# A change to a kernel

A Trainium2 kernel in raw Bass. Each change is traced through the code before it is run; then its result is given, and at the end why.

## The inputs

From the reference program:

~~~python
kernel_name = 'mk_flamingo_gated_d2_seqx_r4_414dc5'
~~~

The reference program's inputs, by name, type and shape:

~~~text
x: float32 [8, 112, 256]
ctx_768: float32 [8, 375, 192]
g_xattn: float32 [2]
g_ffn: float32 [2]
L0_xattn_Wq: float32 [256, 256]
L0_xattn_bq: float32 [256]
L0_xattn_Wk: float32 [192, 256]
L0_xattn_bk: float32 [256]
L0_xattn_Wv: float32 [192, 256]
L0_xattn_bv: float32 [256]
L0_xattn_Wo: float32 [256, 256]
L0_xattn_bo: float32 [256]
L0_ffn_ln_gamma: float32 [256]
L0_ffn_ln_beta: float32 [256]
L0_ffn_abel_w: float32 [256, 256]
L0_ffn_abel_b: float32 [256]
L0_ffn_moe_gate_w: float32 [256, 8]
L0_ffn_moe_gate_b: float32 [8]
L0_ffn_ew1: float32 [8, 256, 512]
L0_ffn_eb1: float32 [8, 512]
L0_ffn_ew2: float32 [8, 512, 256]
L0_ffn_eb2: float32 [8, 256]
L0_ffn_gens: float32 [3, 256, 256]
L0_ffn_gc_w: float32 [512, 1]
L0_ffn_gc_b: float32 [1]
L1_xattn_Wq: float32 [256, 1024]
L1_xattn_Wk: float32 [192, 1024]
L1_xattn_Wv: float32 [192, 1024]
L1_xattn_Wo: float32 [1024, 256]
L1_xattn_bo: float32 [256]
L1_xattn_q_down: float32 [256, 32]
L1_xattn_q_up: float32 [32, 1024]
L1_xattn_q_alpha: float32 [1]
L1_xattn_k_down: float32 [192, 32]
L1_xattn_k_up: float32 [32, 1024]
L1_xattn_k_alpha: float32 [1]
L1_xattn_v_down: float32 [192, 32]
L1_xattn_v_up: float32 [32, 1024]
L1_xattn_v_alpha: float32 [1]
L1_xattn_o_down: float32 [1024, 32]
L1_xattn_o_up: float32 [32, 256]
L1_xattn_o_alpha: float32 [1]
L1_xattn_Wk_ipa: float32 [192, 1024]
L1_xattn_Wv_ipa: float32 [192, 1024]
L1_ffn_Wg_s: float32 [512, 256]
L1_ffn_Wu_s: float32 [512, 256]
L1_ffn_Wd_s: float32 [256, 512]
L1_ffn_Wg: float32 [8, 512, 256]
L1_ffn_Wu: float32 [8, 512, 256]
L1_ffn_Wd: float32 [8, 256, 512]
L1_ffn_Wr: float32 [8, 256]
L1_ffn_rb: float32 [8]
~~~

## The kernel

This version passes the check below. Parts that the changes do not touch are left out, as marked.

~~~python
from contextlib import ExitStack
import concourse.bass as bass
from concourse import mybir
F32 = mybir.dt.float32
F16 = mybir.dt.float16
U32 = mybir.dt.uint32
ALU = mybir.AluOpType
ACT = mybir.ActivationFunctionType
AX = mybir.AxisListType
B, S, C = 8, 112, 256
KV, CKV = 375, 192
H = 16
KC = CKV // 2
CHUNK = 125
NCH = KV // CHUNK
T = B * S
HT = T // 2
E = 8
FF = 512
NM = FF // 128
WS = 64.0
CLAMP = 10000.0
EPS = 1e-5
IPA = 4
ORG = KV - IPA
RANK = 32
HS = 16.0
OS = 16.0
SQ, DEG = 2, 8
PARTS = ((0, 0), (0, 1), (1, 0))
ROW = {}
_at = 0
for _n, _l in (("bq", C), ("bo0", C), ("abel_b", C), ("gate_b", E), ("bo1", C), ("rb", E)):
    ROW[_n] = (_at, _l)
    _at += _l
ROWS = _at
PA0 = {"Wq": (0, C), "Wo": (2 * C, C), "abel": (4 * C, C), "gate": (6 * C, E), "router1": (6 * C + 2 * E, E)}
# ... lines 38 to 43 stand in the diff
    def __init__(self, index, dim):
        self.index, self.dim = index, dim
        self.width = H * dim
        self.tiles = self.width // 128
        self.qt = min(4, self.tiles)
        self.per_tile = 128 // dim
# ... lines 50 to 58 left out
        if index == 0:
            at = {0: 0, 1: 1, 2: 2, 3: 6, 4: 8, 5: 10}
            out_at = {0: 4, 1: 7}
        else:
            at = {n: n for n in range(len(self.front))}
            at = {n: min(15, n) for n in range(len(self.front))}
            out_at = {0: 4, 1: 5, 2: 8}
        self.steps = [[] for _ in range(H)]
        for n, u in enumerate(self.front):
            self.steps[at[n]].append(("front", u))
        for n, u in enumerate(self.out):
# ... lines 70 to 80 left out
def build(nc, a, out):
    ctx = ExitStack()
    with ctx:
# ... lines 84 to 90 left out
        xT = sb("xT", [128, 2, 2, T], F16)
        cT = sb("cT", [KC + 1, 2, 2, B * KV], F16)
        ST = sb("ST", [128, 2, STAGE_N])
        W0 = sb("W0", [128, 2, PA0_N], F16)
        WKV0 = sb("WKV0", [KC + 1, 2, 4 * C], F16)
        RW = sb("RW", [1, 2, ROWS], F16)
        W1 = sb("W1", [128, 2, 8 * 1024], F16)
        qz = sb("qz", [128, 2, 2, H, S], F16)
        KT = sb("KT", [128, 12288], F16)
        V = sb("V", [128, 2, 2, NCH, 1024], F16)
        WI1 = KT[0:KC, 0:8192].rearrange("p (q n) -> p q n", q=2)
        flat = ST[:, :, :].rearrange("p a n -> p (a n)")
        P_ = flat[0:S, 0:2 * KV].rearrange("p (a n) -> p a n", a=2)
        SC = flat[0:S, 768:768 + 2 * KV].rearrange("p (a n) -> p a n", a=2)
        OB = flat[0:S, 1536:1536 + 1024]
        PT = flat[0:CHUNK, 2560:2560 + 2 * NCH * S].bitcast(F16)\
            .rearrange("p (a q c n) -> p a q c n", a=2, q=2, c=NCH)
        OT = flat[:, 3328:3328 + 8 * S].bitcast(F16).rearrange("p (q t n) -> p q t n", q=2, t=8)
        qu = flat[:, 4352:4352 + 4 * S].bitcast(F16).rearrange("p (a q t n) -> p a q t n", a=2, q=2, t=2)
        mask = sb("mask", [128, 8], F16)
        qflat = qz[:, :, :, :, :].rearrange("p a q h n -> p (a q h n)")
        hf = qflat[:, 0:8 * HT].bitcast(F32).rearrange("p (a n) -> p a n", a=HB)
        sg = qflat[:, 8 * HT:16 * HT].bitcast(F32).rearrange("p (a n) -> p a n", a=HB)
        identf = sb("identf", [128, 128])
        ones16 = sb("ones16", [1, 512], F16)
        os16 = sb("os16", [1, S], F16)
# ... lines 117 to 134 left out
        wdT = sb("wdT", [E, 2, T], F16)
# ... lines 136 to 138 left out
        KI = sb("KI", [128, 2, 8, B * IPA], F16)
        zi = sb("zi", [S, 3, H, IPA])
        pn = sb("pn", [S, 2, H, IPA])
        si = sb("si", [S, 3, H])
        eb2 = sb("eb2", [E, 2, C], F16)
        zz = sb("zz", [S, 3, B])
        pb = [ctx.enter_context(nc.psum_tensor(f"pb{i}", [128, 512], F32)) for i in range(8)]
        SB_, TB_, OBK, GB = pb[0:2], pb[2:4], pb[4:6], pb[6:8]
        vi_dram = nc.dram_tensor("vi_scratch", [B * IPA, 2, 1024], F16).ap()
        kT = [[KT[:, (2 * p + q) * 3000:(2 * p + q + 1) * 3000].rearrange("p (t k) -> p t k", t=8)
               for q in range(2)] for p in range(2)]
        MW = KT[:, :].rearrange("p (u q n) -> p u q n", u=2, q=2)
        VF = V[:, :, :, :, :].rearrange("p a b c d -> p (a b c d)")
        HTt = VF[:, 0:2 * 2 * NM * HT].rearrange("p (u q m n) -> p u q m n", u=2, q=2, m=NM)
        AB = VF[0:S, 7168:7168 + 2 * B * C].bitcast(F32).rearrange("p (b c) -> p b c", b=B)
        junk = VF[0:S, 0:2 * B * C].bitcast(F32).rearrange("p (b c) -> p b c", b=B)
        KF = KT[:, :].rearrange("p (u n) -> p u n", u=4)
# ... lines 156 to 159 left out
        eye = sg[:, :, :].rearrange("p a b -> p (a b)")[:, 0:512]
# ... lines 161 to 168 left out
        names = """x_in small_in ident_set const_set ones_set
            tanh_done lora_scale
            chunk_lora_mm chunk_added chunk_hi chunk_lo
            ln_stats ln_aggr ln_small ln_sqrt ln_norm ln_tmm ln_thi ln_tlo
            ipa_mm ipa_hi ipa_lo ipa_stored ipa_ctx ffn mix""".split()
# ... lines 174 to 176 left out
            for n in """s_mm clip_done mx_done exp_done t_mm hi_done lo_done pv_mm g_mm g_hi g_free
                    qz_done o_rd r_done x_up ipa_patch ipa_z ipa_m ipa_e ipa_s ipa_r ipa_pn vi_in""".split():
                s[f"{n}{L}"] = sem(f"{n}{L}")
            for n in """m_in0 m_in1 m_hi m_lo u_mm u_act u_hf u_hi u_lo d_mm acc_done
                    up_sg rt_mm rt_lg rt_m8 rt_i8 rt_sm rt_wd rt_act f_mm f_act f_dve""".split():
                s[f"{n}_{L}"] = sem(f"{n}_{L}")
# ... lines 183 to 198 stand in the diff
            (1, ROWS, a["rows"], RW[:, 0, :], RW[:, 1, :], []),
            (E, C, a["eb2"], eb2[:, 0, :], eb2[:, 1, :], []),
        ]
        for k in range(2):
            for g in range(2):
# ... lines 204 to 213 stand in the diff
            lora = []
            for kt in range(kk // rows):
# ... lines 216 to 223 stand in the diff
            chunks1.append((KC, 2048, a["w1" + name], WI1[:, 0, j * 2048:(j + 1) * 2048],
                            WI1[:, 1, j * 2048:(j + 1) * 2048], []))
        chunks = chunks0 + chunks1
        lora_before = [sum(len(c[5]) for c in chunks[:n]) for n in range(len(chunks) + 1)]
        def staged(n, c0, w):
            o = (n % STAGES) * CHUNK_N + c0
            return flat[0:chunks[n][0], o:o + w]
        def chunks_sync(sp, first, last):
            for n in range(first, last):
                if n >= STAGES:
                    sp.wait_ge(s["chunk_lo"], n - STAGES + 1)
                sp.dma_start(staged(n, 0, chunks[n][1]), chunks[n][2]).then_inc(s["chunk_in"][n % STAGES], 16)
        def chunk_arrived(eng, n):
            eng.wait_ge(s["chunk_in"][n % STAGES], 16 * (n // STAGES + 1))
        def chunks_tensor(pe, first, last):
            for n in range(first, last):
                for j, (c0, w, rows, dn, up, _) in enumerate(chunks[n][5]):
                    k = lora_before[n] + j
                    if j == 0 and k == 0:
# ... lines 243 to 251 stand in the diff
                for j, (c0, w, r, dn, up, which) in enumerate(lora):
                    k = lora_before[n] + j
                    if j == 0:
                        chunk_arrived(dve, n)
                    if k == 0:
                        dve.wait_ge(s["lora_scale"], 3)
                    dve.wait_ge(s["chunk_lora_mm"], k + 1)
                    dve.scalar_tensor_tensor(staged(n, c0, w), GB[k % 2][0:rows, 0:w], lora_s[0:rows, which:which + 1],
                                             staged(n, c0, w), ALU.mult, ALU.add).then_inc(s["chunk_added"], 1)
# ... lines 261 to 267 stand in the diff
                    adds(n)
                if n + 1 < last and chunks[n][5]:
                    adds(n + 1)
                cut(n)
        def chunks_scalar(act, first, last):
            for n in range(first, last):
                rows, cols, src, hi, lo, lora = chunks[n]
                chunk_arrived(act, n)
                if lora:
                    act.wait_ge(s["chunk_added"], lora_before[n + 1])
                act.activation(hi, staged(n, 0, cols), ACT.Copy,
                               scale=WS if n not in plain else 1.0).then_inc(s["chunk_hi"], 1)
        plain = set(range(4, 8))
        NC0, NC1 = len(chunks0), len(chunks)
        def norm_vector(dve, r, src, dst):
# ... lines 283 to 304 left out
            for b in range(B):
                dve.tensor_scalar(dst[:, b, :], src[:, b, :], mv[:, b, 0:1], lnc[:, 6, b:b + 1],
                                  ALU.subtract, ALU.mult).then_inc(nn_, 1)
# ... lines 308 to 311 left out
        def turn_tensor(pe, r, src):
            for n, (k, g) in enumerate(GROUPS):
# ... lines 314 to 316 left out
                for j in range(4):
                    mm = pe.transpose(GB[i % 2][:, j * S:(j + 1) * S], src[:, 4 * g + j, k * 128:(k + 1) * 128],
                                      identf[0:S, 0:S])
                mm.then_inc(s["ln_tmm"], 1)
        def turn_scalar(act, r):
            for n, (k, g) in enumerate(GROUPS):
                i = 4 * r + n
                act.wait_ge(s["ln_tmm"], i + 1)
                act.activation(xT[:, 0, k, g * HT:(g + 1) * HT], GB[i % 2][:, 0:HT], ACT.Copy)\
                   .then_inc(s["ln_thi"], 1)
        def turn_vector(dve, r):
            for n, (k, g) in enumerate(GROUPS):
                i = 4 * r + n
                dve.wait_ge(s["ln_thi"], i + 1)
                dve.scalar_tensor_tensor(xT[:, 1, k, g * HT:(g + 1) * HT], GB[i % 2][:, 0:HT], 1.0,
                                         xT[:, 0, k, g * HT:(g + 1) * HT], ALU.mult, ALU.subtract)\
# ... lines 333 to 356 left out
        def prologue_units(L):
            found, done = [], 0
            for n, u in enumerate(L.front):
# ... lines 360 to 362 left out
        def tail_units(L):
# ... lines 364 to 366 left out
            for n, u in enumerate(L.out):
# ... lines 368 to 370 left out
        def front_done(L, bv, bs, which):
            F, U, _, _ = counts(L)
# ... lines 373 to 384 left out
        def attention_tensor(pe, L):
# ... lines 386 to 401 left out
            def unit(kind, u, n, ns, bv, bs, behind=1):
# ... lines 403 to 405 left out
                rows = KC + 1 if l == 0 else KC
                if u[0] == "q":
                    for t in range(L.qt):
                        i = 0
                        for k in range(2):
                            for qa, qb in PARTS:
                                mm = pe.matmul(bank[:, t * S:(t + 1) * S], wq(qa, k, u[1] * 4 + t),
# ... lines 413 to 415 left out
                        if l == 0:
                            for q in range(2):
                                mm = pe.matmul(bank[:, t * S:(t + 1) * S], row("bq", q)[:, t * 128:(t + 1) * 128],
                                               ones16[:, 0:S], start=False, stop=(q == 1))
                elif u[0] == "k":
                    i = 0
                    for k in range(2):
                        for qa, qb in PARTS:
                            kr = KC + (k if l == 0 else 0)
                            mm = pe.matmul(bank[:, 0:L.keys], wk(qa, k, u[1]),
                                           cT[0:kr, qb, k, bass.ds(bv * KV, L.keys)], start=(i == 0), stop=(i == 5))
                            i += 1
                elif u[0] == "v":
                    m = min(CHUNK, L.keys - u[1] * CHUNK)
                    i = 0
                    for k in range(2):
                        for qa, qb in PARTS:
                            kr = KC + (k if l == 0 else 0)
                            mm = pe.matmul(bank[0:m, 0:L.vw], cT[0:kr, qa, k, bass.ds(bv * KV + u[1] * CHUNK, m)],
                                           wv(qb, k, u[2]), start=(i == 0), stop=(i == 5))
                            i += 1
                elif u[0] == "i":
                    pe.wait_ge(g_free, front_done(L, bv, bs, "q"))
                    for h in range(H):
                        for i, (qa, qb) in enumerate(PARTS):
                            mm = pe.matmul(bank[0:S, h * IPA:(h + 1) * IPA], qz[:, bs % 2, qa, h, :],
                                           KI[:, qb, h // 2, bass.ds(bv * IPA, IPA)], start=(i == 0), stop=(i == 2))
                elif u[0] == "t":
                    if u[1] == 0:
                        pe.wait_ge(s[f"o_rd{l}"], bv + 1)
                    for j in range(L.qt):
                        c0 = (u[1] * 4 + j) * 128
                        mm = pe.transpose(bank[:, j * S:(j + 1) * S], OB[:, c0:c0 + 128], identf[0:S, 0:S])
                else:
# ... lines 450 to 455 left out
                    for q in range(2):
                        mm = pe.matmul(bank[0:S, 0:C], (os16 if l else ones16)[:, 0:S], row(f"bo{l}", q), start=False, stop=(q == 1))
                mm.then_inc(g_mm, 1)
            def scores(bv, bs, h):
# ... lines 460 to 466 left out
                for n, (qa, qb) in enumerate(PARTS):
                    mm = pe.matmul(SB_[st % 2][0:S, 0:L.keys], qz[:, bs % 2, qa, h, :],
                                   kT[bs % 2][qb][:, h // L.per_tile, 0:L.keys], start=(n == 0), stop=(n == 2))
                mm.then_inc(s[f"s_mm{l}"], 1)
            def turn(i, st):
# ... lines 472 to 474 left out
                for c in range(NCH):
                    mm = pe.transpose(TB_[st % 2][0:CHUNK, c * S:(c + 1) * S],
                                      P_[:, st % 2, c * CHUNK:(c + 1) * CHUNK], identf[0:S, 0:S])
                mm.then_inc(s[f"t_mm{l}"], 1)
            def weigh(bv, bs, h):
# ... lines 480 to 488 left out
                for c in range(NCH):
                    for qa, qb in PARTS:
                        mm = pe.matmul(psum_out(L, h), PT[:, st % 2, qa, c, :],
# ... lines 492 to 494 left out
                mm.then_inc(s[f"pv_mm{l}"], 1)
            def batch(where, bv, bs):
                todo = unit_numbers(L, where, bv, bs)
                at = {u: ns for _, kind, u, n, ns, _ in todo if kind == "out"}
# ... lines 499 to 532 left out
        def attention_scalar(act, L):
            l = L.index
            g_mm, g_hi = s[f"g_mm{l}"], s[f"g_hi{l}"]
            def unit(kind, u, n, ns, bv, bs):
# ... lines 537 to 540 left out
                if u[0] == "q" and l == 0:
                    act.activation(qu[:, bs % 2, 0, :, :], bank[:, 0:2 * S].rearrange("p (t n) -> p t n", t=2),
                                   ACT.Copy, scale=QSCALE[0]).then_inc(g_hi, 1)
# ... lines 544 to 549 left out
                elif u[0] == "k":
                    act.activation(kT[bs % 2][0][:, u[1], 0:L.keys], bank[:, 0:L.keys], ACT.Copy,
                                   scale=1.0 / WS).then_inc(g_hi, 1)
                elif u[0] == "v":
                    m = min(CHUNK, L.keys - u[1] * CHUNK)
                    act.activation(V[0:m, bs % 2, 0, u[1], u[2] * 512:u[2] * 512 + L.vw], bank[0:m, 0:L.vw],
                                   ACT.Copy, scale=1.0 / WS).then_inc(g_hi, 1)
# ... lines 557 to 571 left out
            def hi(i, st):
# ... lines 573 to 575 left out
                act.activation(PT[:, st % 2, 0, :, :], TB_[st % 2][0:CHUNK, 0:NCH * S]
                               .rearrange("p (c n) -> p c n", c=NCH), ACT.Copy).then_inc(s[f"hi_done{l}"], 1)
# ... lines 578 to 606 left out
        def attention_vector(dve, L):
# ... lines 608 to 610 left out
            def unit(kind, u, n, ns, nh, bv, bs):
# ... lines 612 to 641 left out
                else:
# ... lines 643 to 647 left out
                    dve.tensor_tensor(zi[:, 0, :, :], sc, bc(si[:, 0, :].unsqueeze(2), [S, H, IPA]),
                                      ALU.subtract).then_inc(s["ipa_z1"], 1)
# ... lines 650 to 652 left out
            def ipa_rest(bv, bs):
# ... lines 654 to 660 left out
                dve.tensor_tensor(pn[:, bs % 2, :, :], zi[:, 1, :, :], bc(si[:, 2, :].unsqueeze(2), [S, H, IPA]),
# ... lines 662 to 675 left out
            def lo(i, st):
# ... lines 677 to 694 left out
            def batch(where, bv, bs):
                todo = unit_numbers(L, where, bv, bs)
                for h in range(H):
                    maxima(bv, bs, h)
                    if bs or h >= 2:
                        lo(bv * H + h - 2, bs * H + h - 2)
# ... lines 701 to 718 left out
            for i in range(B * H - 2, B * H):
                lo(i, i)
# ... lines 721 to 723 left out
        def attention_gpsimd(pool, L):
            l = L.index
            if l == 0:
                def masks(bv, bs):
                    pool.wait_ge(s["g_free0"], front_done(L, bv, bs, "q"))
                    for q in range(2):
                        for t in range(2):
                            pool.tensor_tensor(qz[:, bs % 2, q, 8 * t:8 * t + 8, :],
                                               bc(qu[:, bs % 2, q, t, :].unsqueeze(1), [128, 8, S]),
# ... lines 733 to 741 left out
            def patches(bv, bs):
                pool.wait_ge(s["ipa_pn1"], bv + 1)
                for h in range(H):
                    i, st = bv * H + h, bs * H + h
                    pool.wait_ge(s["exp_done1"], i + 1)
                    pool.tensor_tensor(P_[:, st % 2, ORG:KV], pn[:, bs % 2, h, :],
                                       bc(sums[:, bs % 2, h:h + 1], [S, IPA]), ALU.mult)\
# ... lines 749 to 755 left out
        def attention_sync(sp, L):
            for b in range(B):
                if b >= 2:
                    sp.wait_ge(s["pv_mm1"], (b - 1) * H)
                for q in range(2):
# ... lines 761 to 807 stand in the diff
            name, bias = ("gate", "gate_b") if l == 0 else ("router1", "rb")
            pe.wait_ge(s["ln_tlo"], turned)
            for b in range(B):
                dst = pb[4][0:S, b * E:(b + 1) * E]
                i = 0
                for k in range(2):
                    for qa, qb in PARTS:
                        pe.matmul(dst, xT[:, qa, k, b * S:(b + 1) * S], w0(name, qb, k), start=(i == 0), stop=False)
                        i += 1
                for q in range(2):
                    mm = pe.matmul(dst, ones16[:, 0:S], row(bias, q), start=False, stop=(q == 1))
            mm.then_inc(s[f"rt_mm_{l}"], 1)
        def router_scalar(act, l):
# ... lines 821 to 823 left out
            else:
                act.wait_ge(s["rt_mm_1"], 1)
                act.activation(lg[:, :, :], pb[4][0:S, 0:B * E].rearrange("p (b e) -> p b e", b=B), ACT.Sigmoid,
                               scale=1.0 / WS).then_inc(s["rt_lg_1"], 1)
        def router_vector(dve, l):
            sm, n = s[f"rt_sm_{l}"], 0
            if l == 0:
                dve.wait_ge(s["rt_mm_0"], 1)
                dve.tensor_scalar(lg[:, :, :], pb[4][0:S, 0:B * E].rearrange("p (b e) -> p b e", b=B), 1.0 / WS,
# ... lines 833 to 840 left out
            if l == 0:
                dve.tensor_tensor(w12[:, 2, :], m8[:, :, 0], m8[:, :, 1], ALU.subtract).then_inc(sm, 1)
# ... lines 843 to 862 left out
            dve.tensor_scalar(wd[:, :, o:o + E], lg[:, :, :], 1.0 / (WS * HS) if l else 1.0 / WS, None, ALU.mult)\
               .then_inc(s[f"rt_wd_{l}"], 1)
            if l == 1:
                dve.memset(wd[:, :, 0:1], 1.0 / (WS * HS)).then_inc(s["rt_wd_1"], 1)
        def expert_order(e, first, last_split):
            todo = [("up", 0, 0)]
# ... lines 869 to 874 left out
            return todo + [("up", 0, 1), ("down", 0, 0)]
        def experts(n, work, stage, eng):
# ... lines 877 to 880 left out
            def turn(ev, es, first, last):
                for kind, d, half in expert_order(es, first, last):
                    work(kind, ev + d, es + d, half)
# ... lines 884 to 891 left out
        def up_col(l, part, k, m):
            if part == 2:
                return (2 if l else 1) * 1024 + k * C
            return part * 1024 + k * FF + m * 128
        UP_BANKS = [[pb[0:4]], [pb[0:2], pb[2:4] + pb[6:8]]]
        def experts_tensor(pe, l, n, stage="rest"):
            def work(kind, ev, es, half):
                if kind == "up":
                    u0, us = (ev * 2 + half) * NM, (es * 2 + half) * NM
                    if half == 0:
                        pe.wait_ge(s[f"m_lo_{l}"], 2 * ev + 2)
                    for m in range(NM):
                        for part in range(1 + l):
                            banks = UP_BANKS[l][part]
                            if us + m >= len(banks):
                                pe.wait_ge(s["u_hf_1"] if part else s[f"u_act_{l}"], u0 + m - len(banks) + 1)
                            i = 0
                            for k in range(2):
                                for qa, qb in PARTS:
                                    c = up_col(l, part, k, m)
                                    mm = pe.matmul(banks[m % len(banks)][:, 0:HT], MW[:, es % 2, qa, c:c + 128],
                                                   xT[:, qb, k, half * HT:(half + 1) * HT],
                                                   start=(i == 0), stop=(i == 5))
                                    i += 1
                        mm.then_inc(s[f"u_mm_{l}"], 1)
                    if l == 0 and es == 0 and half == 0:
                        biases_tensor(pe)
                elif kind == "down":
                    d0, dst = (ev * 2 + half) * 4, (es * 2 + half) * 4
                    pe.wait_ge(s[f"u_lo_{l}"], d0 + 4)
                    for j in range(4):
# ... lines 923 to 925 left out
                        for k in range(NM):
                            for qa, qb in PARTS:
                                c = up_col(l, 2, k, 0)
                                mm = pe.matmul(OBK[j % 2][0:S, 0:C], HTt[:, half, qa, k, j * S:(j + 1) * S],
                                               MW[:, es % 2, qb, c:c + C], start=(i == 0), stop=(i == 3 * NM - 1))
                                i += 1
                        mm.then_inc(s[f"d_mm_{l}"], 1)
            experts(n, work, stage, pe)
        MN = [2048, 3072]
        def experts_scalar(act, l, n, stage):
            def work(kind, ev, es, half):
                if kind == "cut":
                    c = slice(0, 1024) if half == 0 else slice(1024, MN[l])
                    act.wait_ge(s[f"m_in{es % 2}_{l}"], (ev + 2 - es % 2) * 8)
                    if es >= 2:
                        act.wait_ge(s[f"d_mm_{l}"], (ev - 1) * 8 - (4 if half == 0 else 0))
# ... lines 942 to 959 left out
        def experts_vector(dve, l, n, stage, ready=None):
            def work(kind, ev, es, half):
                if kind == "cut":
                    c = slice(0, 1024) if half == 0 else slice(1024, MN[l])
                    dve.wait_ge(s[f"m_hi_{l}"], 2 * ev + half + 1)
# ... lines 965 to 969 left out
                elif kind == "up":
                    u0, us = (ev * 2 + half) * NM, (es * 2 + half) * NM
                    for m in range(NM):
                        n_, ns = u0 + m, us + m
                        dve.wait_ge(s[f"u_act_{l}"], n_ + 1)
                        if l == 1:
                            if ns >= HB:
                                dve.wait_ge(s["u_lo_1"], n_ - HB + 1)
# ... lines 978 to 980 left out
                            dve.wait_ge(s["u_hf_1"], n_ + 1)
                        if m == 0 and es >= 1:
                            dve.wait_ge(s[f"d_mm_{l}"], ((ev - 1) * 2 + half + 1) * 4)
                        dve.tensor_copy(HTt[:, half, 0, m, :], hf[:, m % HB, :]).then_inc(s[f"u_hi_{l}"], 1)
                        dve.wait_ge(s[f"u_hi_{l}"], n_ + 1)
                        dve.tensor_tensor(HTt[:, half, 1, m, :], hf[:, m % HB, :], HTt[:, half, 0, m, :],
                                          ALU.subtract).then_inc(s[f"u_lo_{l}"], 1)
# ... lines 988 to 1005 left out
        def experts_sync(sp, l, n):
            for e in range(n):
                if e >= 2:
                    sp.wait_ge(s[f"m_lo_{l}"], 2 * (e - 1))
                sp.dma_start(ST[:, e % 2, 0:MN[l]], a[f"moe{l}"][e, :, :]).then_inc(s[f"m_in{e % 2}_{l}"], 16)
        def abel_tensor(pe):
            for b in range(B):
# ... lines 1013 to 1020 left out
                for q in range(2):
                    mm = pe.matmul(GB[b % 2][0:S, 0:C], ones16[:, 0:S], row("abel_b", q), start=False, stop=(q == 1))
                mm.then_inc(s["f_mm_0"], 1)
        def biases_tensor(pe):
            pe.wait_ge(s["rt_wd_0"], 1)
            for g in range(2):
                for j in range(4):
                    mm = pe.transpose(pb[4 + g][0:E, j * S:(j + 1) * S], wd[:, 4 * g + j, 0:E], identf[0:S, 0:S])
                mm.then_inc(s["f_mm_0"], 1)
            pe.wait_ge(s["f_dve_0"], 2)
            pe.wait_ge(s["f_act_0"], B)
            for b in range(B):
                if b >= 2:
                    pe.wait_ge(s["f_dve_0"], 2 + b - 1)
                for i, (qa, qb) in enumerate(PARTS):
                    mm = pe.matmul(GB[b % 2][0:S, 0:C], wdT[:, qa, b * S:(b + 1) * S], eb2[:, qb, :],
                                   start=(i == 0), stop=(i == 2))
                mm.then_inc(s["f_mm_0"], 1)
        def abel_scalar(act):
            for b in range(B):
                act.wait_ge(s["f_mm_0"], b + 1)
                act.activation(AB[:, b, :], GB[b % 2][0:S, 0:C], ACT.Gelu, scale=1.0 / WS).then_inc(s["f_act_0"], 1)
# ... lines 1043 to 1063 left out
        def expm_tensor(pe):
            pe.wait_ge(s["e_lo"], 4)
            for n, (kind, g, t) in enumerate(EU):
# ... lines 1067 to 1071 left out
                if kind == "turn":
                    for c in range(2):
                        for m in range(2):
                            mm = pe.transpose(bank[:, c * 256 + m * 128:c * 256 + (m + 1) * 128],
                                              RF[:, g, m, c * 128:(c + 1) * 128], identf[:, :])
                else:
                    left = BT if kind == "horner" else RT
                    right = 2 if kind == "pair" else g
                    for m in range(2):
                        i = 0
                        for k in range(2):
                            for qa, qb in PARTS:
                                mm = pe.matmul(bank[:, m * 256:(m + 1) * 256], left[:, qa, g, k, m * 128:(m + 1) * 128],
                                               R16[:, qb, right, k, :], start=(i == 0), stop=(i == 5))
                                i += 1
                mm.then_inc(s["e_mm"], 1)
        flatg = ST[:, :, 0:3 * 512].rearrange("p a (g n) -> p a g n", g=3)
        def expm_scalar(act):
            act.wait_ge(s["e_in"], 32)
            act.activation(BT[:, 0, :, :, :].rearrange("p g k n -> p g (k n)"), flatg[:, 0, :, :], ACT.Copy,
                           scale=WS / 2 ** SQ).then_inc(s["e_hi"], 1)
            for g in range(3):
                act.wait_ge(s["e_f"], 2 + g + 1)
                act.activation(R16[:, 0, g, :, :], RF[:, g, :, :], ACT.Copy).then_inc(s["e_hi"], 1)
            nf = 0
            for n, (kind, g, t) in enumerate(EU):
# ... lines 1098 to 1105 left out
                act.activation(dst, src, ACT.Copy).then_inc(s["e_hi"], 1)
        def expm_vector(dve):
# ... lines 1108 to 1114 left out
            for g in range(3):
                dve.scalar_tensor_tensor(RF[:, g, :, :].rearrange("p k n -> p (k n)"), flatg[:, 1, g, :],
                                         WS / 2 ** SQ / DEG, eye, ALU.mult, ALU.add).then_inc(s["e_f"], 1)
            dve.wait_ge(s["e_hi"], 1)
            dve.scalar_tensor_tensor(BT[:, 1, :, :, :].rearrange("p g k n -> p g (k n)"), flatg[:, 0, :, :],
                                     WS / 2 ** SQ, BT[:, 0, :, :, :].rearrange("p g k n -> p g (k n)"),
                                     ALU.mult, ALU.subtract).then_inc(s["e_lo"], 1)
            for g in range(3):
                dve.wait_ge(s["e_hi"], 2 + g)
                dve.tensor_tensor(R16[:, 1, g, :, :], RF[:, g, :, :], R16[:, 0, g, :, :], ALU.subtract)\
                   .then_inc(s["e_lo"], 1)
            def cut(n):
# ... lines 1127 to 1134 left out
                dve.tensor_tensor(dst, src, hi_, ALU.subtract).then_inc(s["e_lo"], 1)
            nf = 0
            for n, (kind, g, t) in enumerate(EU):
# ... lines 1138 to 1141 left out
                if kind != "turn":
# ... lines 1143 to 1146 left out
                    if kind == "horner":
                        x = dve.scalar_tensor_tensor(RF[:, g, :, :].rearrange("p k n -> p (k n)"), pb[n % 3][:, :],
                                                     1.0 / (WS * t), eye, ALU.mult, ALU.add)
                    else:
                        x = dve.tensor_scalar(RF[:, r, :, :], src, 1.0 / WS, None, ALU.mult)
# ... lines 1152 to 1156 left out
        def mix_tensor(pe, turned):
            pe.wait_ge(s["ln_tlo"], turned)
            pe.wait_ge(s["e_lo"], 4 + len(EU))
            for b in range(B):
# ... lines 1161 to 1163 left out
                for k in range(2):
                    for qa, qb in PARTS:
                        mm = pe.matmul(GB[b % 2][0:S, 0:C], xT[:, qa, k, b * S:(b + 1) * S], R16[:, qb, 2, k, :],
                                       start=(i == 0), stop=(i == 5))
                        i += 1
                mm.then_inc(s["f_mm_0"], 1)
        def gate_abel_vector(dve):
# ... lines 1171 to 1173 left out
            for b in range(B):
                if b >= HB:
                    dve.wait_ge(s["mix"], 1 + b - HB + 1)
                dve.tensor_tensor_reduce(sg[0:S, b % HB, 0:C], AB[:, b, :], gam[:, 2, :], 1.0, 0.0, ALU.mult,
# ... lines 1178 to 1185 left out
        def mix_scalar(act):
            act.wait_ge(s["mix"], 2 * B + 4)
            act.activation(zz[:, 1, :], zz[:, 0, :], ACT.Sigmoid, bias=gc_b[:, 0:1], scale=1.0)\
               .then_inc(s["f_act_0"], 1)
        def mix_vector(dve):
# ... lines 1191 to 1195 left out
            for b in range(B):
                dve.wait_ge(s["f_mm_0"], B + 2 + B + b + 1)
                dve.scalar_tensor_tensor(Z[:, b, :], GB[b % 2][0:S, 0:C], 1.0 / WS, AB[:, b, :], ALU.mult,
                                         ALU.subtract).then_inc(s["f_dve_0"], 1)
# ... lines 1200 to 1207 left out
            for b in range(B):
                dve.scalar_tensor_tensor(X[:, b, :], Z[:, b, :], zz[:, 2, b:b + 1], X[:, b, :], ALU.mult,
                                         ALU.add).then_inc(s["ffn"], 1)
        FFN0 = 2 + B
# ... lines 1212 to 1215 left out
        def _(sp):
            sp.dma_start(X[:, :, :], a["x"].rearrange("b s c -> s b c")).then_inc(s["x_in"], 16)
            sp.dma_start(tg[:, :], a["gates"].partition_broadcast(S)).then_inc(s["small_in"], 16)
            sp.dma_start(lora_s[:, :], a["alphas"].partition_broadcast(128)).then_inc(s["small_in"], 16)
            sp.dma_start(gam[:, :, :], a["vecs"].partition_broadcast(S)).then_inc(s["small_in"], 16)
            sp.dma_start(b1[:, :, :], a["eb1"]).then_inc(s["small_in"], 16)
            sp.dma_start(gc_b[:, :], a["gc_b"].partition_broadcast(S)).then_inc(s["small_in"], 16)
            chunks_sync(sp, 0, NC0)
            if PHASES >= 2:
                sp.wait_ge(s["g_free0"], G_ALL[0])
                experts_sync(sp, 0, E)
                sp.wait_ge(s["m_lo_0"], 2 * E)
                for j in range(2):
                    sp.dma_start(ST[:, j, 0:3 * 512], a["gens"][j, :, :]).then_inc(s["e_in"], 16)
            if PHASES >= 3:
                sp.wait_ge(s["e_f"], 5)
# ... lines 1232 to 1238 stand in the diff
                attention_sync(sp, layers[1])
            if PHASES >= 4:
                sp.wait_ge(s["g_free1"], G_ALL[1])
                experts_sync(sp, 1, E + 1)
            if PHASES == 1:
                sp.wait_ge(s["g_free0"], G_ALL[0])
            if PHASES == 2:
                sp.wait_ge(s["ffn"], FFN0)
            if PHASES == 3:
                sp.wait_ge(s["g_free1"], G_ALL[1])
            if PHASES == 4:
                sp.wait_ge(s["ffn"], FFN0 + 1)
            sp.dma_start(out.rearrange("b s c -> s b c"), X[:, :, :]).then_inc(s["x_in"], 16)
            sp.wait_ge(s["x_in"], 32)
        @block.gpsimd
        def _(pool):
# ... lines 1255 to 1262 left out
            pool.wait_ge(s["ident_set"], 4)
            pool.affine_select(out=mask[:, :], in_=mask[:, :], compare_op=ALU.is_ge, fill=0.0, base=15,
                               pattern=[[16, 8]], channel_multiplier=-1).then_inc(s["ident_set"], 1)
            pool.iota(iota8[:, :], [[1, E]], base=0, channel_multiplier=0, allow_small_or_imprecise_dtypes=True)\
                .then_inc(s["ident_set"], 1)
# ... lines 1268 to 1274 stand in the diff
        def _(act):
            norm_scalar(act, 0)
            act.wait_ge(s["small_in"], 16 * 5)
            act.activation(tg[:, :], tg[:, :], ACT.Tanh).then_inc(s["tanh_done"], 1)
            chunks_scalar(act, 0, NC0)
            turn_scalar(act, 0)
            attention_scalar(act, layers[0])
            if PHASES >= 2:
# ... lines 1283 to 1286 left out
                router_scalar(act, 0)
                abel_scalar(act)
                experts_scalar(act, 0, E, "rest")
                turn_scalar(act, 2)
                expm_scalar(act)
# ... lines 1292 to 1299 stand in the diff
                act.wait_ge(s["const_set"], 1)
                attention_scalar(act, layers[1])
            if PHASES >= 4:
                norm_scalar(act, 4)
                experts_scalar(act, 1, E + 1, "first")
# ... lines 1305 to 1308 left out
        def _(dve):
            dve.memset(ones16[:, :], 1.0).then_inc(s["ones_set"], 1)
            dve.memset(os16[:, :], OS).then_inc(s["ones_set"], 1)
            dve.memset(cT[KC:KC + 1, 0, 1, :], 1.0).then_inc(s["ones_set"], 1)
            dve.memset(cT[KC:KC + 1, 1, 1, :], 0.0).then_inc(s["ones_set"], 1)
            dve.wait_ge(s["x_in"], 16)
            norm_vector(dve, 0, X, Y)
            chunks_vector(dve, 0, NC0)
            turn_vector(dve, 0)
            dve.wait_ge(s["tanh_done"], 1)
            dve.tensor_scalar(tgs[:, 0:1], tg[:, 0:1], 1.0 / WS, None, ALU.mult).then_inc(s["lora_scale"], 1)
            dve.tensor_scalar(tgs[:, 1:2], tg[:, 2:3], 1.0 / (WS * OS), None, ALU.mult).then_inc(s["lora_scale"], 1)
            dve.tensor_scalar(lora_s[:, :], lora_s[:, :], 1.0 / (RANK * WS * WS), None, ALU.mult)\
# ... lines 1322 to 1324 left out
            if PHASES >= 2:
# ... lines 1326 to 1329 left out
                dve.tensor_tensor(Z[:, :, :], Z[:, :, :], bc(gam[:, 0:1, :], [S, B, C]), ALU.mult).then_inc(s["ffn"], 1)
                dve.wait_ge(s["ffn"], 1)
                dve.tensor_tensor(Z[:, :, :], Z[:, :, :], bc(gam[:, 1:2, :], [S, B, C]), ALU.add).then_inc(s["ffn"], 1)
# ... lines 1333 to 1337 left out
                turn_vector(dve, 2)
                expm_vector(dve)
                mix_vector(dve)
            if PHASES >= 3:
                dve.wait_ge(s["ffn"], FFN0)
                norm_vector(dve, 3, X, Y)
                chunks_vector(dve, NC0, NC0 + LORA_CHUNKS)
                turn_vector(dve, 3)
                chunks_vector(dve, NC0 + LORA_CHUNKS, NC1)
                for q in range(2):
                    for k in range(2):
                        dve.tensor_copy(ci_sb[:, q, k, :].rearrange("p (b n) -> p b n", b=B), cI[q][k])\
                           .then_inc(s["ipa_ctx"], 1)
                ipa_vector(dve)
                dve.wait_ge(s["const_set"], 1)
                attention_vector(dve, layers[1])
            if PHASES >= 4:
                dve.wait_ge(s["g_free1"], G_ALL[1])
                norm_vector(dve, 4, X, Y)
                turn_vector(dve, 4)
                experts_vector(dve, 1, E + 1, "first")
# ... lines 1359 to 1363 left out
                dve.scalar_tensor_tensor(X[:, :, :].rearrange("p b c -> p (b c)"),
                                         Z[:, :, :].rearrange("p b c -> p (b c)"), tg[:, 3:4],
                                         X[:, :, :].rearrange("p b c -> p (b c)"), ALU.mult, ALU.add)\
                   .then_inc(s["ffn"], 1)
        @block.tensor
        def _(pe):
# ... lines 1370 to 1373 left out
            pe.wait_ge(s["chunk_lo"], NC0)
            pe.wait_ge(s["ones_set"], 4)
            attention_tensor(pe, layers[0])
            if PHASES >= 2:
                pe.wait_ge(s["ffn"], 2)
                turn_tensor(pe, 1, Z)
                router_tensor(pe, 0, 8)
                if PHASES >= 3 or True:
                    pe.wait_ge(s["chunk_lo"], NC0)
# ... lines 1383 to 1388 left out
            if PHASES >= 3:
                pe.wait_ge(s["ln_norm"], 4 * B)
                turn_tensor(pe, 3, Y)
                pe.wait_ge(s["ln_tlo"], 16)
                chunks_tensor(pe, NC0, NC1)
                pe.wait_ge(s["chunk_added"], lora_before[NC1])
                pe.wait_ge(s["chunk_lo"], NC1)
# ... lines 1396 to 1402 stand in the diff
                pe.wait_ge(s["ln_norm"], 5 * B)
                turn_tensor(pe, 4, Y)
                router_tensor(pe, 1, 20)
                experts_tensor(pe, 1, E + 1)
def _layout(inputs, np):
    i = {k: np.asarray(v) for k, v in inputs.items()}
    f = np.float32
    def tiles(w, rows):
        n = w.shape[0] // rows
        return w.reshape(n, rows, -1).transpose(1, 0, 2).reshape(rows, -1)
    def biased(w, b):
        t = w.reshape(2, KC, -1)
        last = np.stack([np.zeros_like(b), b])[:, None, :]
        return np.concatenate([t, last], 1).transpose(1, 0, 2).reshape(KC + 1, -1)
    out = {
        "x": i["x"],
        "ctxT": i["ctx_768"].reshape(B * KV, CKV).T,
        "pa0": np.concatenate([tiles(w, 128) for w in (i["L0_xattn_Wq"], i["L0_xattn_Wo"], i["L0_ffn_abel_w"],
                                                       i["L0_ffn_moe_gate_w"], i["L1_ffn_Wr"].T)], 1),
        "kv0": np.concatenate([biased(i["L0_xattn_Wk"], i["L0_xattn_bk"]),
                               biased(i["L0_xattn_Wv"], i["L0_xattn_bv"])], 1),
        "rows": np.concatenate([i["L0_xattn_bq"], i["L0_xattn_bo"], i["L0_ffn_abel_b"], i["L0_ffn_moe_gate_b"],
                                i["L1_xattn_bo"], i["L1_ffn_rb"]])[None, :],
        "gates": np.stack([i["g_xattn"][0], i["g_ffn"][0], i["g_xattn"][1], i["g_ffn"][1]]),
        "alphas": np.concatenate([i["L1_xattn_q_alpha"], i["L1_xattn_k_alpha"], i["L1_xattn_v_alpha"],
                                  i["L1_xattn_o_alpha"]]),
        "vecs": np.stack([i["L0_ffn_ln_gamma"], i["L0_ffn_ln_beta"], i["L0_ffn_gc_w"][0:C, 0],
# ... lines 1430 to 1432 left out
        "eb2": i["L0_ffn_eb2"],
        "moe0": np.stack([np.concatenate([tiles(i["L0_ffn_ew1"][e], 128), tiles(i["L0_ffn_ew2"][e], 128)], 1)
                          for e in range(E)]),
        "moe1": np.stack([np.concatenate([tiles(w.T, 128) for w in (g, u, d)], 1) for g, u, d in
                          [(i["L1_ffn_Wg_s"], i["L1_ffn_Wu_s"], i["L1_ffn_Wd_s"])] +
# ... lines 1438 to 1446 stand in the diff
        "w1o": tiles(i["L1_xattn_Wo"], 128),
        "w1ki": tiles(i["L1_xattn_Wk_ipa"], KC),
        "w1vi": tiles(i["L1_xattn_Wv_ipa"], KC),
    }
    return {k: np.ascontiguousarray(v) for k, v in out.items()}
# ... lines 1452 to 1464 left out
~~~

## The check

Each version is built for the chip and then run in the instruction-level simulator with its race detector on. The run must end, and the outputs must be finite and agree with the reference within bounds. A version can fail by a data race, a semaphore race, a deadlock, NaN or inf, wrong values, a read of memory that it has not written, or a refusal by the build. The simulator fills memory that was never written with NaN and refuses most reads of bytes that still belong to an earlier tile.

## Change 1, to the kernel above

~~~diff
--- before.py
+++ after.py
@@ -38,6 +38,7 @@
 PA0_N = 6 * C + 4 * E
 STAGE_N = 3072
 HB = 4
+DOWN_N, UP_N = C + 2 * CKV + 1024, 3 * 1024 + C
 STAGES, CHUNK_N = 3, 2048
 LN_SMALL = 7
 class Layer:
@@ -183,16 +184,14 @@
         for n in "e_mm e_hi e_lo e_f e_in".split():
             s[n] = sem(n)
         layers = [Layer(0, 16), Layer(1, 64)]
-        LD = VF[0:RANK, 0:2 * 4992].rearrange("p (q n) -> p q n", q=2)
-        LO = {}
-        o = 0
-        for n_, l_ in (("qd", C), ("qu", 1024), ("kd", CKV), ("ku", 1024),
-                       ("vd", CKV), ("vu", 1024), ("od", 1024), ("ou", C)):
-            LO[n_] = (o, l_)
-            o += l_
-        LORA_N = o
-        def lo_(name, q, a0, n):
-            return LD[:, q, LO[name][0] + a0:LO[name][0] + a0 + n]
+        LD = VF[0:3 * RANK, 0:DOWN_N + UP_N]
+        LO, at = {}, 0
+        for factor, length in (("qd", C), ("kd", CKV), ("vd", CKV), ("od", 1024),
+                               ("qu", 1024), ("ku", 1024), ("vu", 1024), ("ou", C)):
+            LO[factor] = at
+            at += length
+        def lo_(name, c0, n):
+            return LD[:, LO[name] + c0:LO[name] + c0 + n]
         chunks0 = [
             (128, PA0_N, a["pa0"], W0[:, 0, :], W0[:, 1, :], []),
             (KC + 1, 4 * C, a["kv0"], WKV0[:, 0, :], WKV0[:, 1, :], []),
@@ -204,10 +203,13 @@
                 c0, c1 = g * 4 * KV, (g + 1) * 4 * KV
                 chunks0.append((KC, 4 * KV, a["ctxT"][k * KC:(k + 1) * KC, c0:c1],
                                 cT[0:KC, 0, k, c0:c1], cT[0:KC, 1, k, c0:c1], []))
-        third = LORA_N // 3
-        chunks1 = [(RANK, third, a["lora"][:, j:j + third], LD[:, 0, j:j + third], LD[:, 1, j:j + third], [])
-                   for j in range(0, LORA_N, third)]
-        LORA_CHUNKS = len(chunks1)
+        half = UP_N // 2
+        lora_cols = [(0, DOWN_N), (DOWN_N, half), (DOWN_N + half, half)]
+        LORA_CHUNKS = len(lora_cols)
+        lo_rows = {len(chunks0) + j: slice(2 * RANK, 3 * RANK) if j == 0 else slice(RANK, 2 * RANK)
+                   for j in range(LORA_CHUNKS)}
+        chunks1 = [(3 * RANK, w, a["lora"][:, c0:c0 + w], LD[:, c0:c0 + w],
+                    LD[lo_rows[len(chunks0) + j], c0:c0 + w], []) for j, (c0, w) in enumerate(lora_cols)]
         specs = [("q", 0, 128, C, 1024, "qd", "qu"), ("k", 1, KC, CKV, 1024, "kd", "ku"),
                  ("v", 2, KC, CKV, 1024, "vd", "vu"), ("o", 3, 128, 1024, C, "od", "ou")]
         for name, j, rows, kk, cols, dn, up in specs:
@@ -216,8 +218,7 @@
                 for c0 in range(0, cols, 512):
                     w = min(512, cols)
                     lora.append((kt * cols + c0, w, rows,
-                                 [lo_(dn, q, kt * rows, rows) for q in range(2)],
-                                 [lo_(up, q, c0, w) for q in range(2)], j))
+                                 lo_(dn, kt * rows, rows), lo_(up, c0, w), j))
             chunks1.append((rows, 2048, a["w1" + name], W1[0:rows, 0, j * 2048:(j + 1) * 2048],
                             W1[0:rows, 1, j * 2048:(j + 1) * 2048], lora))
         for j, name in enumerate(("ki", "vi")):
@@ -243,9 +244,8 @@
                         pe.wait_ge(s["chunk_lo"], len(chunks0) + LORA_CHUNKS)
                     if k >= 2:
                         pe.wait_ge(s["chunk_added"], k - 1)
-                    for i, (qa, qb) in enumerate(PARTS):
-                        mm = pe.matmul(GB[k % 2][0:rows, 0:w], dn[qa], up[qb], start=(i == 0), stop=(i == 2))
-                    mm.then_inc(s["chunk_lora_mm"], 1)
+                    pe.matmul(GB[k % 2][0:rows, 0:w], dn, up, start=True, stop=True)\
+                      .then_inc(s["chunk_lora_mm"], 1)
         def chunks_vector(dve, first, last):
             def adds(n):
                 rows, lora = chunks[n][0], chunks[n][5]
@@ -261,7 +261,8 @@
             def cut(n):
                 rows, cols, src, hi, lo, lora = chunks[n]
                 dve.wait_ge(s["chunk_hi"], n + 1)
-                dve.scalar_tensor_tensor(lo, staged(n, 0, cols), WS if n not in plain else 1.0, hi,
+                part = lo_rows.get(n, slice(0, rows))
+                dve.scalar_tensor_tensor(lo, staged(n, 0, cols)[part], WS if n not in plain else 1.0, hi[part],
                                          ALU.mult, ALU.subtract).then_inc(s["chunk_lo"], 1)
             for n in range(first, last):
                 if n == first or (chunks[n][5] and not chunks[n - 1][5]):
@@ -761,47 +762,46 @@
                     sp.dma_start(V[CHUNK - IPA:CHUNK, b % 2, q, NCH - 1, :],
                                  vi_dram[b * IPA:(b + 1) * IPA, q, :]).then_inc(s[f"vi_in{b % 2}"], 16)
         cI = [[cT[0:KC, q, k, :].rearrange("p (b n) -> p b n", b=B)[:, :, ORG:KV] for k in range(2)] for q in range(2)]
-        vi_sb = hf[0:B * IPA, :, :].rearrange("p a b -> p (a b)").bitcast(F16)[:, 0:1024]
-        vi_sb2 = sg[0:B * IPA, :, :].rearrange("p a b -> p (a b)").bitcast(F16)[:, 0:1024]
-        ci_sb = hf[0:KC, 1, 0:2 * 2 * B * IPA // 2].bitcast(F16).rearrange("p (q k n) -> p q k n", q=2, k=2)
+        vi_sb = flat[0:B * IPA, 4352:4864].bitcast(F16)
+        vi_sb2 = flat[0:B * IPA, 4864:5376].bitcast(F16)
+        ci_sb = flat[0:KC, 5376:5376 + 2 * B * IPA].bitcast(F16).rearrange("p (q k n) -> p q k n", q=2, k=2)
         def ipa_tensor(pe):
             for t in range(8):
-                if t >= 2:
-                    pe.wait_ge(s["ipa_lo"], t - 1)
                 i = 0
                 for k in range(2):
                     for qa, qb in PARTS:
-                        mm = pe.matmul(GB[t % 2][:, 0:B * IPA], WI1[:, qa, k * 1024 + t * 128:k * 1024 + (t + 1) * 128],
+                        mm = pe.matmul(GB[0][:, t * B * IPA:(t + 1) * B * IPA],
+                                       WI1[:, qa, k * 1024 + t * 128:k * 1024 + (t + 1) * 128],
                                        ci_sb[:, qb, k, :], start=(i == 0), stop=(i == 5))
                         i += 1
-                mm.then_inc(s["ipa_mm"], 1)
+            mm.then_inc(s["ipa_mm"], 1)
             for w in range(2):
-                pe.wait_ge(s["ipa_lo"], 7 + w)
+                if w:
+                    pe.wait_ge(s["ipa_lo"], 1)
                 i = 0
                 for k in range(2):
                     for qa, qb in PARTS:
-                        mm = pe.matmul(GB[w % 2][0:B * IPA, :], ci_sb[:, qa, k, :],
+                        mm = pe.matmul(GB[1 - w][0:B * IPA, :], ci_sb[:, qa, k, :],
                                        WI1[:, qb, 2048 + k * 1024 + w * 512:2048 + k * 1024 + (w + 1) * 512],
                                        start=(i == 0), stop=(i == 5))
                         i += 1
                 mm.then_inc(s["ipa_mm"], 1)
         def ipa_scalar(act):
-            for t in range(8):
-                act.wait_ge(s["ipa_mm"], t + 1)
-                act.activation(KI[:, 0, t, :], GB[t % 2][:, 0:B * IPA], ACT.Copy, scale=1.0 / WS)\
-                   .then_inc(s["ipa_hi"], 1)
+            act.wait_ge(s["ipa_mm"], 1)
+            act.activation(KI[:, 0, :, :].rearrange("p t n -> p (t n)"), GB[0][:, 0:8 * B * IPA], ACT.Copy,
+                           scale=1.0 / WS).then_inc(s["ipa_hi"], 1)
             for w in range(2):
-                act.wait_ge(s["ipa_mm"], 9 + w)
-                act.activation(vi_sb[:, w * 512:(w + 1) * 512], GB[w % 2][0:B * IPA, :], ACT.Copy, scale=1.0 / WS)\
+                act.wait_ge(s["ipa_mm"], 2 + w)
+                act.activation(vi_sb[:, w * 512:(w + 1) * 512], GB[1 - w][0:B * IPA, :], ACT.Copy, scale=1.0 / WS)\
                    .then_inc(s["ipa_hi"], 1)
         def ipa_vector(dve):
-            for t in range(8):
-                dve.wait_ge(s["ipa_hi"], t + 1)
-                dve.scalar_tensor_tensor(KI[:, 1, t, :], GB[t % 2][:, 0:B * IPA], 1.0 / WS, KI[:, 0, t, :],
-                                         ALU.mult, ALU.subtract).then_inc(s["ipa_lo"], 1)
+            dve.wait_ge(s["ipa_hi"], 1)
+            dve.scalar_tensor_tensor(KI[:, 1, :, :].rearrange("p t n -> p (t n)"), GB[0][:, 0:8 * B * IPA], 1.0 / WS,
+                                     KI[:, 0, :, :].rearrange("p t n -> p (t n)"),
+                                     ALU.mult, ALU.subtract).then_inc(s["ipa_lo"], 1)
             for w in range(2):
-                dve.wait_ge(s["ipa_hi"], 9 + w)
-                dve.scalar_tensor_tensor(vi_sb2[:, w * 512:(w + 1) * 512], GB[w % 2][0:B * IPA, :], 1.0 / WS,
+                dve.wait_ge(s["ipa_hi"], 2 + w)
+                dve.scalar_tensor_tensor(vi_sb2[:, w * 512:(w + 1) * 512], GB[1 - w][0:B * IPA, :], 1.0 / WS,
                                          vi_sb[:, w * 512:(w + 1) * 512], ALU.mult, ALU.subtract)\
                    .then_inc(s["ipa_lo"], 1)
         def router_tensor(pe, l, turned):
@@ -1232,7 +1232,7 @@
                 sp.wait_ge(s["e_lo"], 1)
                 sp.wait_ge(s["chunk_lo"], NC0)
                 chunks_sync(sp, NC0, NC1)
-                sp.wait_ge(s["ipa_lo"], 10)
+                sp.wait_ge(s["ipa_lo"], 3)
                 for q, part in enumerate((vi_sb, vi_sb2)):
                     sp.dma_start(vi_dram[:, q, :], part).then_inc(s["ipa_stored"], 16)
                 sp.wait_ge(s["ipa_stored"], 32)
@@ -1268,7 +1268,7 @@
             pool.wait_ge(s["ident_set"], 5)
             attention_gpsimd(pool, layers[0])
             if PHASES >= 3:
-                pool.wait_ge(s["ipa_stored"], 32)
+                pool.wait_ge(s["ffn"], FFN0)
                 pool.memset(qflat, 0.0).then_inc(s["const_set"], 1)
                 attention_gpsimd(pool, layers[1])
         @block.scalar
@@ -1292,8 +1292,9 @@
                 mix_scalar(act)
             if PHASES >= 3:
                 act.wait_ge(s["ffn"], FFN0)
-                chunks_scalar(act, NC0, NC0 + LORA_CHUNKS)
+                chunks_scalar(act, NC0, NC0 + 2)
                 norm_scalar(act, 3)
+                chunks_scalar(act, NC0 + 2, NC0 + LORA_CHUNKS)
                 turn_scalar(act, 3)
                 chunks_scalar(act, NC0 + LORA_CHUNKS, NC1)
                 ipa_scalar(act)
@@ -1396,7 +1397,7 @@
                 pe.wait_ge(s["ipa_ctx"], 4)
                 ipa_tensor(pe)
                 pe.wait_ge(s["ln_tlo"], 16)
-                pe.wait_ge(s["ipa_lo"], 10)
+                pe.wait_ge(s["ipa_lo"], 3)
                 pe.wait_ge(s["const_set"], 1)
                 attention_tensor(pe, layers[1])
             if PHASES >= 4:
@@ -1438,9 +1439,8 @@
                           [(i["L1_ffn_Wg"][e], i["L1_ffn_Wu"][e], i["L1_ffn_Wd"][e]) for e in range(E)]]),
         "gens": np.stack([np.concatenate([tiles(m, 128) for m in ms], 1) for ms in
                           (i["L0_ffn_gens"].transpose(0, 2, 1), i["L0_ffn_gens"])]),
-        "lora": np.concatenate([i["L1_xattn_q_down"].T, i["L1_xattn_q_up"], i["L1_xattn_k_down"].T,
-                                i["L1_xattn_k_up"], i["L1_xattn_v_down"].T, i["L1_xattn_v_up"],
-                                i["L1_xattn_o_down"].T, i["L1_xattn_o_up"]], 1),
+        "lora": np.tile(np.concatenate([i[f"L1_xattn_{n}_down"].T for n in "qkvo"] +
+                                       [i[f"L1_xattn_{n}_up"] for n in "qkvo"], 1), (3, 1)),
         "w1q": tiles(i["L1_xattn_Wq"], 128),
         "w1k": tiles(i["L1_xattn_Wk"], KC),
         "w1v": tiles(i["L1_xattn_Wv"], KC),
~~~

### Trace

1. The hunks in order.
   - `DOWN_N`, `UP_N` are added: 256+384+1024 = 1664 and 3072+256 = 3328.
   - 4-space
   - The lora chunks are 96 rows high, with `lo_rows` per chunk.
   - `specs` pass single `dn`/`up` operands; three lora matmuls become one into `GB[k % 2]`.
   - `cut` works on a row slice `part`.
   - `vi_sb`, `vi_sb2`, `ci_sb` move from `hf`/`sg` into `flat`.
   - IPA batches eight tiles into `GB[0]`; `ipa_mm`, `ipa_hi` and `ipa_lo` now total 3.
   - SP and PE wait `ipa_lo` 3; Pool waits `ffn` instead of `ipa_stored`.
   - ACT does two lora chunks before `norm_scalar(act, 3)` and the third after it.
   - The `lora` layout puts downs first, then ups, tiled three times.

2. Lora layout. The host order is qd 256, kd 192, vd 192, od 1024, qu 1024, ku 1024, vu 1024, ou 256. `LO` gives qd 0, kd 256, vd 448, od 640, qu 1664, ku 2688, vu 3712, ou 4736, ending at 4992. `half` is 1664, so chunks 8, 9, 10 cover 0, 1664 and 3328, each 1664 wide, inside `CHUNK_N` 2048. The split at 3328 falls inside `ku`, which is harmless because the first lora matmul waits `chunk_lo` for 8+3 = 11.

3. Does one K=96 product equal the three partial products? ACT writes hi to all 96 rows. For chunk 8 (downs), DVE overwrites rows 64:96 with lo; for 9 and 10 (ups), rows 32:64. Rows 0:32 give dn hi × up hi, rows 32:64 dn hi × up lo, rows 64:96 dn lo × up hi. These are exactly `PARTS`, and the scale WS² is unchanged.

4. Legality and order of the new `cut`. Output, staged source and `hi[part]` all start at partition 64 (or 32), so the quadrants match. Output and `hi[part]` are the same elements in lockstep, preceded by `dve.wait_ge(s["chunk_hi"], n + 1)`. Other chunks get `slice(0, rows)`, the former extent. K=96 starts at partition 0, and `start=True, stop=True` on one matmul is a complete group. Reuse of `GB[k % 2]` still waits `chunk_added` k-1: k=2 waits 1, k=3 waits 2.

5. Aliases of `LD`. It now reaches rows 32:96 of `VF` but only columns 0:4992. `HTt` (0:7168) and `junk` (0:4096) overlap; `AB` (from 7168) no longer does. ACT's first hi write follows `act.wait_ge(s["ffn"], FFN0)`, value 10, which is the last X update: 2 plus 8. Down matmuls and mix reads of `VF` precede that. A printed use of `HTt` in layer 1 comes after attention. Nothing shown reads rows 32:96 in between.

6. Can the split around `norm_scalar` deadlock? SP loads 8, 9, 10 at `chunk_lo` 6, 7, 8, all met by layer 0's eight chunks. ACT does 8 and 9, then norm 3; DVE does `norm_vector` first, then cuts. Norm needs no chunk cut, and chunk 10 needs no cut of 8. Chunk 11's load waits `chunk_lo` 9, reached once DVE leaves norm. `chunk_hi` still rises in chunk order 9, 10, 11. No cycle.

7. New places in `flat`. `vi_sb` is 4352:4864, `vi_sb2` 4864:5376, `ci_sb` 5376:5440 (64 fp32 = 128 fp16 = 2·2·32). All are inside staging slot 2, columns 4096:6144, used by chunks 8, 11 and 14. Is chunk 14 finished when `ci_sb` is written? ACT's read of 14 is covered by DVE's wait `chunk_hi` 17 in cut 16. The DMA is covered by arrival. DVE's own read in cut 14 precedes cuts 15, 16 and the copies on the same queue. No semaphore separates that read from the write, but VectorE's queue is strict FIFO per the Trainium skill's PSUM page, and the copy writes after two further 2048-wide instructions. The skill's stale-data warning for this engine concerns read after write; here the read is the older access.

8. The writes of `vi_sb` by ACT. They follow `ipa_mm` 2, which follows PE's wait for `ipa_ctx` 4 and `chunk_lo` NC1, so DVE's staging reads are done. The reads of `ci_sb` by PE are gated by `ipa_ctx`. Layer 1 attention uses `P_` to 750, `SC` to 1518, `OB` to 2560, `PT` to 3232, `OT` to 4224. `qu` at 4352 appears printed only for layer 0. So the store of `vi_sb` to DRAM may run beside attention without overlap; the SP store waits `ipa_lo` 3, which implies all three `ipa_hi`.

9. IPA banks. Tiles t=0, 4, 7 write `GB[0]` columns 0:32, 128:160, 224:256, within 512. Could a later `start=True` destroy an earlier tile? The PSUM page says it clears bits over the bank, not data, and each group ends before the next begins. The one increment rides on the last matmul, and matmuls complete in order. Before this, PE has waited the last `chunk_added`, so both GB banks are free.

10. IPA counts by hand. PE: `ipa_mm` 1; w=0 writes `GB[1]` unblocked, `ipa_mm` 2; w=1 writes `GB[0]` after `ipa_lo` 1, `ipa_mm` 3. ACT reads `GB[0]` at 1, giving `ipa_hi` 1; `GB[1]` at 2; `GB[0]` at 3. DVE reads `GB[0]` after `ipa_hi` 1, giving `ipa_lo` 1; `GB[1]` after `ipa_hi` 2; `GB[0]` after `ipa_hi` 3. While DVE reads `GB[0]`, ACT and PE can touch only `GB[1]`, or PE is held. While DVE reads `GB[1]`, PE and then ACT use `GB[0]`. No bank has two engines at once. `KI[:, 0, :, :]` flattened as (t n) matches t*32+n.

11. Pool's earlier memset. `qflat` covers `hf` and `sg`. The old wait protected `vi_sb`, `vi_sb2` and `ci_sb` there; all three have left. Remaining users are layer 0 attention through `qz`, the layer 0 expert buffers, `eye` and the gate reduction, all before `ffn` 10: `eye` is consumed by expm, whose results feed mix. The hidden norm lines show no known use of `qflat`. DVE, ACT and PE still wait `const_set` before layer 1. Pool patches touch only `P_`, `pn` and `sums`; the `V` patches remain on SP after its `ipa_stored` 32.

12. Weighing. No step leads to a failure. The riskiest new access is `ci_sb` over chunk 14's staging, closed by `chunk_hi` 17 for ACT and by queue order for DVE. The early memset comes next, closed by `ffn` 10. The forecast is that the version passes.

Verdict before the run: it passes the check (chance of passing: 83 in 100).

### Result

The version failed with a data race.

~~~text
RaceCondition: Single-core race (core 0)
WRITE(ST) without proper synchronization with prior op READ(ST) which is DVE instruction #1025, but this WRITE is only synchronized with DVE instructions through #1024.
Prior Instruction I-4076 : DVE TensorScalarPtr wait:S[chunk_hi]>=15 out=[dt.float16@W1_set+14336:[[16384, 128], [1, 2048]]] in=[dt.float32@ST_set+4096:[[6144, 128], [1, 2048]], 64, dt.float16@W1_set+6144:[[16384, 128], [1, 2048]]] op0=AluOpType.mult reverse0=False op1=AluOpType.subtract reverse1=False apply_transpose=False is_tensor_scalar_addr=False is_scalar_tensor_tensor=True is_tensor_tensor_scan=False negate_second_output=False  update:S[chunk_lo]++1
Current Instruction I-4081 : DVE TensorCopy out=[dt.float16@ST_set+10752:[[12288, 96], [1, 32]]] in=[dt.float16@cT_set+371:[[12000, 96], [375, 8], [1, 4]]]  update:S[ipa_ctx]++1
~~~

## Trying a fix

The message names a write after read inside VectorE. I-4076 waits `chunk_hi` 15, so it is `cut(14)`, reading chunk 14's staged columns from `ST+4096`. I-4081 is the first `ci_sb` copy; its offset 10752 is fp16, hence fp32 column 5376, inside that 4096:6144 read. The change set this off by moving `ci_sb` from `hf` into `flat`. Step 7 saw the overlap but relied on queue order. Waiting `chunk_hi` 16 and 17 proves ACT's progress, not that DVE instruction #1025 completed; its completion is counted by `chunk_lo`, which DVE never waits on here. The repair must wait on that count before all four copies. Waiting for `NC1`, the final 17, is complete and unambiguous. ACT's `vi_sb` writes already follow PE's wait for `chunk_lo` `NC1`; later `vi_sb2` writes inherit the new wait.

~~~diff
--- before.py
+++ after.py
@@ -1346,4 +1346,5 @@
                 turn_vector(dve, 3)
                 chunks_vector(dve, NC0 + LORA_CHUNKS, NC1)
+                dve.wait_ge(s["chunk_lo"], NC1)
                 for q in range(2):
                     for k in range(2):
~~~

The wait stands after cut 16 has been issued and before the first `ci_sb` write. There are 8 + 3 + 4 + 2 = 17 chunks, each adding one to `chunk_lo`, so it can be met without PE or Pool doing IPA work and brings no deadlock. It covers `vi_sb2` as well. The remaining risk is a hidden second fault, most likely Pool's earlier memset of `qflat` or the reordered third lora chunk; the printed waits appear to close both. Chance of passing: 87 in 100.

The patched version passed the check.

The pass confirms that a DVE wait on `chunk_lo` closes the reported race, and that `chunk_lo` reaches `NC1` there without a deadlock; the version was not run on a chip. The patch cures the fault for the check with slightly more order than needed: 15 would cover cut 14, and cuts 15 and 16 may no longer overlap the copies. "The repair must wait on that count" is too strong, since a `ci_sb` outside staging would need none. `vi_sb2` was already ordered through `ipa_hi`.

## Why change 1 failed

The deciding rule is the checker's, seen in its message: a later write on VectorE needs a wait or an explicit drain that proves the earlier read complete. The waits in place fall one short. ACT's chunk 16 needs its load, which SP issues at `chunk_lo` 16−3+1 = 14, chunk 13's cut. Before the change `ci_sb` lay in `hf`, outside staging.

On the chip, harm is not expected. The Trainium skill's PSUM page calls VectorE's queue strict FIFO, and two 2048-wide cuts stand between the pair. The stale data measured on its VectorE page is read after write, and one intervening DVE op removed it.

On a chip. Only the checker objects to this; by the code and the pages no harm to the result on a chip follows (not run).

The trace in hindsight. Step 7 found the exact pair and wrote "No semaphore separates that read from the write", then closed it because "VectorE's queue is strict FIFO". It took issue order for completion, without asking whether the race detector accepts that. Step 12 repeated it: "by queue order for DVE".

The printed code warned of this. DVE waits on semaphores that DVE itself raises: `dve.wait_ge(s["ffn"], 1)` between two operations on `Z`, and `dve.wait_ge(s["u_lo_1"], n_ - HB + 1)`, a reuse guard counted by `HB` slots. Following `chunk_hi` 17 back through `sp.wait_ge(s["chunk_lo"], n - STAGES + 1)` would have shown the shortfall.

Step 8 holds: `vi_sb` also lies in slot 2, but PE's wait for `chunk_lo` `NC1` precedes the `ipa_mm` that ACT waits for. The patched version keeps all three buffers there.

To carry over. When a scratch buffer moves into a staging ring, follow the waits back to the last reader of that slot even when reader and writer share VectorE: this checker wants a wait on a semaphore value that includes that reader, or an explicit drain after it, and queue order does not satisfy it.
